# A change to a kernel

A Trainium2 kernel in Tile. Each change is traced through the code before it is run; then its result is given, and at the end why.

## The inputs

From the reference program:

~~~python
kernel_name = 'mk_cond_resid_d4_seqx_r4_d54b1c'
~~~

The reference program's inputs, by name, type and shape:

~~~text
x: float32 [8, 256, 256]
cond_256: float32 [8, 64]
mask_SxS_bk1: bool [256, 256]
L0_cond_Wq: float32 [256, 256]
L0_cond_Wk: float32 [256, 256]
L0_cond_Wv: float32 [256, 256]
L0_cond_Wo: float32 [256, 256]
L0_cond_g1w: float32 [256, 64]
L0_cond_g1b: float32 [256]
L0_cond_b1w: float32 [256, 64]
L0_cond_b1b: float32 [256]
L0_cond_g2w: float32 [256, 64]
L0_cond_g2b: float32 [256]
L0_cond_b2w: float32 [256, 64]
L0_cond_b2b: float32 [256]
L0_cond_gate_w: float32 [1024, 256]
L0_cond_hid_w: float32 [1024, 256]
L0_cond_out_w: float32 [256, 1024]
L1_cond_Wq: float32 [256, 256]
L1_cond_Wk: float32 [256, 256]
L1_cond_Wv: float32 [256, 256]
L1_cond_Wo: float32 [256, 256]
L1_cond_rms_scale: float32 [256]
L1_cond_Wc: float32 [512, 64]
L1_cond_bc: float32 [512]
L2_cond_q_right: float32 [4, 64]
L2_cond_spectral_gate: float32 [1, 1, 1, 64]
L3_cond_rms_w: float32 [256]
L3_cond_wg_W: float32 [256, 8]
L3_cond_wg_b: float32 [8]
L3_cond_gg_W: float32 [64, 8]
L3_cond_gg_b: float32 [8]
L3_cond_W1: float32 [8, 256, 512]
L3_cond_b1: float32 [8, 512]
L3_cond_W2: float32 [8, 512, 512]
L3_cond_b2: float32 [8, 512]
L3_cond_W3: float32 [8, 512, 256]
L3_cond_b3: float32 [8, 256]
~~~

## The kernel

This version passes the check below. Parts that the changes do not touch are left out, as marked.

~~~python
from contextlib import ExitStack
import concourse.bass as bass
import concourse.tile as tile
from concourse import mybir
from concourse.masks import make_identity
from concourse._compat import with_exitstack
F32 = mybir.dt.float32
I32 = mybir.dt.int32
U8 = mybir.dt.uint8
AF = mybir.ActivationFunctionType
ALU = mybir.AluOpType
AX = mybir.AxisListType
PSUM = bass.MemoryType.PSUM
P = 128
B, S, D = 8, 256, 256
C = 64
H, DH = 16, 16
HID = 1024
E, M = 8, 512
KC = D // P
GB = 2
NG = B // GB
TG = GB * S
NTG = TG // P
NT = B * S // P
NQ = S // P
# ... lines 27 to 31 left out
SL = 256
NSLOT = 2 * T // SL + E - 1
# ... lines 34 to 41 left out
def general_path(ctx: ExitStack, tc: tile.TileContext, a: dict, k_: dict):
# ... lines 43 to 56 left out
    work = phase_a.enter_context(tc.tile_pool(name="g_work", bufs=1))
    two = phase_a.enter_context(tc.tile_pool(name="g_two", bufs=2))
    ps_s = phase_a.enter_context(tc.tile_pool(name="g_ps_s", bufs=2, space=PSUM))
    ps_t = phase_a.enter_context(tc.tile_pool(name="g_ps_t", bufs=2, space=PSUM))
    ps_o = phase_a.enter_context(tc.tile_pool(name="g_ps_o", bufs=2, space=PSUM))
    ps_m = phase_a.enter_context(tc.tile_pool(name="g_ps_m", bufs=2, space=PSUM))
# ... lines 63 to 69 left out
        for kc in range(NQ):
# ... lines 71 to 94 left out
    def cond_norm(src, g, j, name):
        rstd = rstd_of(src, 1e-6, name)
        xs = work.tile([P, NTG, D], F32, tag="xs", name=f"xs_{name}")
        for t in range(NTG):
            nc.gpsimd.tensor_scalar(xs[:, t, :], src[:, t, :], rstd[:, t : t + 1], None, ALU.mult)
        xT = work.tile([P, KC, TG], F32, tag="xT", name=f"xT_{name}")
        def put(k, pt):
            for bi in range(GB):
                b = g * GB + bi
                nc.vector.tensor_scalar(
                    xT[:, k, bi * S : (bi + 1) * S], pt[:, bi * S : (bi + 1) * S],
                    aff[:, j, k, b : b + 1], aff[:, j + 1, k, b : b + 1], ALU.mult, ALU.add,
                )
        transposed(xs, name, put)
        return xT
    def plain_T(src, name):
        xT = work.tile([P, KC, TG], F32, tag="xT", name=f"xT_{name}")
        transposed(src, name, lambda k, pt: (nc.vector.tensor_copy if k else nc.scalar.copy)(xT[:, k, :], pt))
        return xT
    def attention(xT, wq, wk, wv, wo, masked, name, done):
# ... lines 115 to 127 left out
        for t0 in range(0, NTG, 2):
            pv = ps_m.tile([P, 2, D], F32, tag="mm", name=f"pv_{name}_{t0}")
            for t in range(2):
                for k in range(KC):
                    nc.tensor.matmul(
                        pv[:, t, :], xT[:, k, (t0 + t) * P : (t0 + t + 1) * P], wv[:, k, :],
                        start=k == 0, stop=k == KC - 1,
                    )
            nc.scalar.copy(v[:, t0 : t0 + 2, :], pv)
        NQ, NP = S // P, H // 2
        steps = [(bi, qc, pr) for bi in range(GB) for qc in range(NQ) for pr in range(NP)]
        st = [{} for _ in steps]
        cur = {}
        def scores(i):
            bi, qc, pr = steps[i]
            t = bi * NQ + qc
            if pr == 0:
                cur[t] = {
                    "den": two.tile([P, H], F32, tag="den", name=f"den_{name}_{t}"),
                    "low": two.tile([P, H], F32, tag="low", name=f"low_{name}_{t}"),
                }
            den, low = cur[t]["den"], cur[t]["low"]
            c, r = pr // 4, slice(32 * (pr % 4), 32 * (pr % 4) + 32)
            sc = ps_s.tile([P, 2, S], F32, tag="s", name=f"s_{name}_{i}")
            nc.tensor.matmul(
                sc, qT[r, c, t * P : (t + 1) * P], kz[r, c, :, bi * S : (bi + 1) * S], start=True, stop=True
            )
            src = sc
            if masked:
                src = two.tile([P, 2, S], F32, tag="sm", name=f"sm_{name}_{i}")
                for j in range(2):
                    nc.vector.tensor_tensor_reduce(
                        src[:, j, :], sc[:, j, :], maskb[:, qc, :], 1.0, NONE_SEEN,
                        ALU.add, ALU.min, low[:, 2 * pr + j : 2 * pr + j + 1],
                    )
            else:
                nc.vector.tensor_reduce(low[:, 2 * pr : 2 * pr + 2], sc, AX.X, ALU.min)
            pe = two.tile([P, 2, S], F32, tag="pe", name=f"pe_{name}_{i}")
            for j in range(2):
                h = 2 * pr + j
                nc.scalar.activation(
                    pe[:, j, :], src[:, j, :], AF.Exp, bias=low[:, h : h + 1], scale=-1.0,
                    accum_out=den[:, h : h + 1],
                )
            st[i]["pe"] = pe
        def turn(i):
            pe = st[i].pop("pe")
            pt = ps_t.tile([P, 2, KC, P], F32, tag="pt", name=f"ptp_{name}_{i}")
            for j in range(2):
                for k in range(S // P):
# ... lines 178 to 181 left out
        def values(i):
            bi, qc, pr = steps[i]
            t = bi * NQ + qc
            peT = st[i].pop("peT")
            if pr == 0:
                cur[t]["o"] = ps_o.tile([P, H, DH], F32, tag="o", name=f"po_{name}_{t}")
            o = cur[t]["o"]
            for j in range(2):
                h = 2 * pr + j
                for k in range(S // P):
                    nc.tensor.matmul(
                        o[:, h, :], peT[:, j, k, :], v[:, bi * NQ + k, h * DH : (h + 1) * DH],
                        start=k == 0, stop=k == S // P - 1,
                    )
            if pr == NP - 1:
                inv = two.tile([P, H], F32, tag="inv", name=f"inv_{name}_{t}")
                nc.vector.reciprocal(inv, cur[t]["den"])
                on = two.tile([P, H, DH], F32, tag="on", name=f"on_{name}_{t}")
                nc.vector.tensor_tensor(on, o, inv.unsqueeze(2).to_broadcast([P, H, DH]), ALU.mult)
                cur[t]["on"] = on
        def project(i):
# ... lines 203 to 206 left out
            on = cur.pop(t)["on"].rearrange("p h d -> p (h d)")
            pt = ps_t.tile([P, KC, P], F32, tag="pt", name=f"pto_{name}_{t}")
            for k in range(KC):
                nc.tensor.transpose(pt[:, k, :], on[:, k * P : (k + 1) * P], ident)
# ... lines 211 to 217 left out
        for i in range(n + 3):
            if i < n:
                scores(i)
            if 0 <= i - 1 < n:
                turn(i - 1)
            if 0 <= i - 2 < n:
                values(i - 2)
            if 0 <= i - 3 < n:
                project(i - 3)
    for g in range(NG):
        x = load_x(g)
        xT = cond_norm(x, g, 0, f"n1_{g}")
        y = work.tile([P, NTG, D], F32, tag="y", name=f"y_{g}")
        xy = work.tile([P, NTG, D], F32, tag="xy", name=f"xy_{g}")
# ... lines 232 to 234 left out
        attention(xT, wq0, wk0, wv0, wo0, False, f"a0_{g}", l0_done)
        yT = cond_norm(y, g, 2, f"n2_{g}")
        hT = []
        for tag, n in (("kz", 4), ("qT", 2), ("v", 2)):
            ht = work.tile([P, n, TG], F32, tag=tag, name=f"hT_{tag}_{g}")
            hT += [ht[:, c, :] for c in range(n)]
        for c in range(HID // P):
            pgt = ps_s.tile([P, TG], F32, tag="s", name=f"pgt_{g}_{c}")
            phd = ps_m.tile([P, TG], F32, tag="mm", name=f"phd_{g}_{c}")
            for ps, w in ((pgt, gate_w), (phd, hid_w)):
                for k in range(KC):
                    nc.tensor.matmul(ps, w[:, k, c * P : (c + 1) * P], yT[:, k, :], start=k == 0, stop=k == KC - 1)
            sg = two.tile([P, TG], F32, tag="sg", name=f"sg_{g}_{c}")
            nc.scalar.activation(sg, pgt, AF.Silu)
            nc.vector.tensor_tensor(hT[c], sg, phd, ALU.mult)
        x2 = work.tile([P, NTG, D], F32, tag="x2", name=f"x2_{g}")
        for t in range(NTG):
            pd = ps_m.tile([P, D], F32, tag="mm", name=f"pd_{g}_{t}")
            for c in range(HID // P):
                nc.tensor.matmul(
                    pd, hT[c][:, t * P : (t + 1) * P], out_w[:, c, :], start=c == 0, stop=c == HID // P - 1
                )
            nc.vector.tensor_tensor(x2[:, t, :], pd, xy[:, t, :], ALU.add)
        mod = two.tile([P, GB, 2 * D], F32, tag="mod", name=f"mod_{g}")
        for bi in range(GB):
            pm = ps_m.tile([P, 2 * D], F32, tag="mm", name=f"pm_{g}_{bi}")
            nc.tensor.matmul(pm, silu_b[:, g * GB + bi, :], wcT, start=True, stop=True)
# ... lines 262 to 266 left out
        xs2 = work.tile([P, NTG, D], F32, tag="xy", name=f"xs2_{g}")
        for t in range(NTG):
            nc.gpsimd.tensor_tensor(xs2[:, t, :], x2[:, t, :], mod[:, t // (S // P), :D], ALU.add)
        o1 = work.tile([P, NTG, D], F32, tag="y", name=f"o1_{g}")
        attention(
            x2T, wq1, wk1, wv1, wo1, True, f"a1_{g}", lambda t, py: nc.scalar.copy(o1[:, t, :], py)
        )
        rstd1 = rstd_of(o1, 1e-6, f"r1_{g}")
        x3 = work.tile([P, NTG, D], F32, tag="xs", name=f"x3_{g}")
        for t in range(NTG):
            om = two.tile([P, D], F32, tag="om", name=f"om_{g}_{t}")
            nc.vector.scalar_tensor_tensor(
                om, o1[:, t, :], rstd1[:, t : t + 1], mod[:, t // (S // P), D:], ALU.mult, ALU.mult
            )
            nc.vector.tensor_tensor(x3[:, t, :], om, xs2[:, t, :], ALU.add)
        x3T = plain_T(x3, f"x3_{g}")
        x4 = acc[:, g * NTG : (g + 1) * NTG, :]
        for t0 in range(0, NTG, 2):
            pr = ps_m.tile([P, 2, D], F32, tag="mm", name=f"prot_{g}_{t0}")
            for t in range(2):
                for k in range(KC):
                    nc.tensor.matmul(
                        pr[:, t, :], x3T[:, k, (t0 + t) * P : (t0 + t + 1) * P], rot_w[:, k, :D],
                        start=k == 0, stop=k == KC - 1,
                    )
            nc.vector.tensor_tensor(x4[:, t0 : t0 + 2, :], pr, x3[:, t0 : t0 + 2, :], ALU.add)
        gs = slice(g * TG, (g + 1) * TG)
        transposed(
            x4, f"x4_{g}",
            lambda k, pt: (nc.vector.tensor_copy if k else nc.scalar.copy)(x4T[:, k, gs], pt),
        )
        rstd3 = rstd_of(x4, 1e-6, f"r3_{g}")
# ... lines 299 to 305 left out
        def small(name, shape=(P, NTG, E)):
            return two.tile(list(shape), F32, tag=f"r_{name}", name=f"r_{name}_{g}")
        lg = small("lg")
        for t in range(NTG):
            nc.vector.scalar_tensor_tensor(
                lg[:, t, :], pl[:, t, :], rstd3[:, t : t + 1], gconst[:, g * GB + t // (S // P), :],
                ALU.mult, ALU.add,
            )
        def over(v):
            return v.unsqueeze(2).to_broadcast([P, NTG, E])
        row = (P, NTG)
        mx = small("mx", row)
        nc.vector.tensor_reduce(mx, lg, AX.X, ALU.max)
        ls = small("ls")
        nc.vector.tensor_tensor(ls, lg, over(mx), ALU.subtract)
        pe = small("pe")
        nc.scalar.activation(pe, ls, AF.Exp)
        sm = small("sm", row)
        nc.vector.tensor_reduce(sm, pe, AX.X, ALU.add)
        si = small("si", row)
        nc.vector.reciprocal(si, sm)
        prob = small("prob")
        nc.vector.tensor_tensor(prob, pe, over(si), ALU.mult)
        def largest(p, name):
            top = small(f"top{name}", row)
            nc.vector.tensor_reduce(top, p, AX.X, ALU.max)
            eq = small(f"eq{name}")
            nc.vector.tensor_tensor(eq, p, over(top), ALU.is_equal)
            rk = small(f"rk{name}")
            nc.vector.tensor_tensor(rk, eq, rank.unsqueeze(1).to_broadcast([P, NTG, E]), ALU.mult)
            first = small(f"first{name}", row)
            nc.vector.tensor_reduce(first, rk, AX.X, ALU.max)
            sel = small(f"sel{name}")
            nc.vector.tensor_tensor(sel, rk, over(first), ALU.is_equal)
            return sel
        sel1 = largest(prob, "1")
        rest = small("rest")
        nc.vector.scalar_tensor_tensor(rest, sel1, -2.0, prob, ALU.mult, ALU.add)
        sel2 = largest(rest, "2")
        both = small("both")
        nc.vector.tensor_tensor(both, sel1, sel2, ALU.add)
        cwg = cw[:, g * NTG : (g + 1) * NTG, :]
        nc.vector.tensor_tensor(cwg, prob, both, ALU.mult)
# ... lines 349 to 351 left out
        cwT = work.tile([E, NTG, P], F32, tag="cwT", name=f"cwT_{g}")
        nc.scalar.copy(cwT, pcw)
        for t0 in range(0, NTG, 2):
# ... lines 355 to 357 left out
            nc.vector.tensor_tensor(x4[:, t0 : t0 + 2, :], pb, x4[:, t0 : t0 + 2, :], ALU.add)
    phase_a.close()
    hp = ctx.enter_context(tc.tile_pool(name="g_hp", bufs=2))
    wexp = ctx.enter_context(tc.tile_pool(name="g_wexp", bufs=2))
    ps_h = ctx.enter_context(tc.tile_pool(name="g_ps_h", bufs=5, space=PSUM))
    ps_e = ctx.enter_context(tc.tile_pool(name="g_ps_e", bufs=3, space=PSUM))
    def hidden(src, w, off, n_in, boff, e, g, name):
        h = hp.tile([P, MC, TG], F32, tag=name, name=f"{name}_{e}_{g}")
        for c in range(MC):
            ph = ps_h.tile([P, TG], F32, tag="h", name=f"p{name}_{e}_{g}_{c}")
            for k in range(n_in):
                o = off + k * M + c * P
                nc.tensor.matmul(ph, w[:, o : o + P], src(k), start=k == 0, stop=k == n_in - 1)
            bias = w[:, boff + c : boff + c + 1]
            nc.vector.tensor_scalar(h[:, c, :], ph, bias, 0.0, ALU.add, ALU.max)
        return h
    for e in range(E):
        w = wexp.tile([P, WROW], F32, tag="w", name=f"gw_{e}")
        nc.sync.dma_start(out=w, in_=a["experts"][e])
        for g in range(NG):
# ... lines 378 to 380 left out
            for t0 in range(0, NTG, 2):
                po = ps_e.tile([P, 2, D], F32, tag="e", name=f"pe_{e}_{g}_{t0}")
# ... lines 383 to 399 left out
def block_kernel(ctx: ExitStack, tc: tile.TileContext, a: dict, out: bass.AP):
# ... lines 401 to 403 left out
    const = ctx.enter_context(tc.tile_pool(name="const", bufs=1))
    dram = ctx.enter_context(tc.tile_pool(name="dram", bufs=1, space=bass.MemoryType.DRAM))
    plan = ctx.enter_context(tc.tile_pool(name="plan", bufs=1))
    tokens = dram.tile([T + SL, D], F32, tag="tokens", name="tokens")
    tokens_r = tokens[0:T, :].rearrange("(q p) c -> p q c", p=P)
    slots = dram.tile([TABLE, 4], I32, tag="slots", name="slots")
    def load(eng, ap, shape, name, dtype=F32):
        t = const.tile(shape, dtype, tag=name, name=name)
        eng.dma_start(out=t, in_=ap)
        return t
    def load_w(eng, name, rows, cols):
        return load(eng, a[name].rearrange("(k p) o -> p k o", p=P), [P, rows // P, cols], name)
    phase_a = ctx.enter_context(ExitStack())
    work = phase_a.enter_context(tc.tile_pool(name="work", bufs=2))
    ps_s = phase_a.enter_context(tc.tile_pool(name="ps_s", bufs=1, space=PSUM))
    ps_o = phase_a.enter_context(tc.tile_pool(name="ps_o", bufs=1, space=PSUM))
    ps_m = phase_a.enter_context(tc.tile_pool(name="ps_m", bufs=3, space=PSUM))
    def load_x(b):
        xt = work.tile([P, NQ, D], F32, tag="x", bufs=3, name=f"x_{b}")
# ... lines 423 to 436 left out
    for n, layer in enumerate(("a0", "a1", "a1")):
        va_bufs[layer].append(const.tile([P, NQ, H, 2, DH], F32, tag=f"va{n}", name=f"va{n}"))
    nc.gpsimd.memset(va_bufs["a0"][0], 1.0)
    invs = const.tile([P, 2 * B * NQ, H], F32, tag="invs", name="invs")
    xs_in = {0: load_x(0), 1: load_x(1)}
    condT = const.tile([P, B], F32, tag="condT", name="condT")
    nc.scalar.dma_start(out=condT[0:C, :], in_=a["condT"])
    nc.scalar.dma_start(out=condT[C:P, :], in_=a["condT"])
    aff_w = work.tile([C, 4, D], F32, tag="pe", bufs=3, name="aff_w")
# ... lines 446 to 460 left out
    maskT8 = load(nc.gpsimd, a["maskT"].rearrange("(q p) k -> p q k", p=P), [P, NQ, S], "maskT8", U8)
# ... lines 462 to 474 left out
    def rsqrt(pool, s, n, scale, eps, name):
        def t(part):
            return pool.tile([P, n], F32, tag=f"rq_{part}{name if pool is const else n}", name=f"rq_{part}_{name}")
        v, y, p = t("v"), t("y"), t("p")
        nc.vector.tensor_scalar(v, s, scale, eps, ALU.mult, ALU.add)
        nc.vector.tensor_scalar(y.bitcast(I32), v.bitcast(I32), -0.5, float(0x5F3759DF), ALU.mult, ALU.add)
        for _ in range(3):
# ... lines 482 to 485 left out
    aff = const.tile([P, 4, KC, B], F32, tag="aff", name="aff")
    for j in range(4):
        pa = ps_m.tile([P, KC, B], F32, tag="m", name=f"paff_{j}")
# ... lines 489 to 497 left out
    before = const.tile([P, P], F32, tag="before", name="before")
# ... lines 499 to 501 left out
    seenT = const.tile([P, NQ, S], F32, tag="seenT", name="seenT")
    tanh_c = const.tile([C, B], F32, tag="tanh_c", name="tanh_c")
    half_c = const.tile([C, B], F32, tag="half_c", name="half_c")
    silu_c = const.tile([C, B], F32, tag="silu_c", name="silu_c")
    silu_b = const.tile([C, B, P], F32, tag="silu_b", name="silu_b")
    wgs = const.tile([P, KC, E], F32, tag="wgs", name="wgs")
    gb_b = const.tile([P, E], F32, tag="gb_b", name="gb_b")
    gconst = const.tile([P, B, E], F32, tag="gconst", name="gconst")
# ... lines 510 to 515 left out
    def unit(src, n, name):
        sq = const.tile([P, n], F32, tag=f"sq_{name}", name=f"sq_{name}")
        nc.vector.tensor_tensor(sq, src, src, ALU.mult)
# ... lines 519 to 522 left out
        nc.vector.tensor_scalar(pm[:, 0, :], src[:, 0:4], inv, None, ALU.mult)
        nc.vector.tensor_scalar(pm[:, 1, :], pm[:, 0, :], -1.0, None, ALU.mult)
        return pm
    def set_up_condition():
        nc.vector.tensor_scalar(seenT, maskT8, -1.0, 1.0, ALU.mult, ALU.add)
        nc.scalar.activation(tanh_c, condT[0:C, :], AF.Tanh, scale=0.5)
        nc.vector.tensor_scalar(half_c, condT[0:C, :], 0.5, None, ALU.mult)
        nc.vector.scalar_tensor_tensor(silu_c, tanh_c, 1.0, half_c, ALU.add, ALU.mult)
        nc.vector.tensor_copy(silu_b, silu_c.unsqueeze(2).to_broadcast([C, B, P]))
        for va in va_bufs["a1"]:
            nc.gpsimd.memset(va, 1.0)
        yield
    def set_up_slots():
        blank = work.tile([P, TABLE // P, 4], I32, tag="oS", name="blank")
        nc.gpsimd.memset(blank, 0)
        slot_no = work.tile([P, TABLE // P], I32, tag="xT", bufs=3, name="slot_no")
        nc.gpsimd.iota(slot_no, [[1, TABLE // P]], base=0, channel_multiplier=TABLE // P)
        nc.vector.tensor_scalar(blank[:, :, 0], slot_no, SL - 1, T, ALU.bitwise_and, ALU.bitwise_or)
        nc.gpsimd.dma_start(out=slots.rearrange("(p j) c -> p j c", p=P), in_=blank)
        zero = work.tile([P, SL // P, D], F32, tag="xs", name="zero")
        nc.gpsimd.memset(zero, 0.0)
        for o in (tokens, out):
            nc.gpsimd.dma_start(out=o[T : T + SL, :].rearrange("(q p) c -> p q c", p=P), in_=zero)
        nc.gpsimd.memset(ones, 1.0)
        nc.gpsimd.affine_select(
            before, ones, [[1, P]], ALU.is_gt, 0.0, base=0, channel_multiplier=-1
        )
        nc.gpsimd.iota(regi, [[REGION, E]], base=0, channel_multiplier=0)
        nc.vector.tensor_copy(region, regi)
        nc.gpsimd.memset(seen[:, 0, :], 0.0)
        yield
    def set_up_router():
        cond_b = work.tile([C, B, P], F32, tag="hT", bufs=1, name="cond_b")
        nc.vector.tensor_copy(cond_b, condT[0:C, :].unsqueeze(2).to_broadcast([C, B, P]))
        for k in range(KC):
            nc.vector.tensor_scalar(wgs[:, k, :], wg[:, k, :], rmsw[:, k : k + 1], None, ALU.mult)
        nc.vector.tensor_tensor(gb_b, wgb_b, ggb_b, ALU.add)
        pg = ps_m.tile([P, B, E], F32, tag="m", name="pgconst")
        for b in range(B):
            nc.tensor.matmul(pg[:, b, :], cond_b[:, b, :], ggw, start=True, stop=True)
        nc.vector.tensor_tensor(gconst, pg, gb_b.unsqueeze(1).to_broadcast([P, B, E]), ALU.add)
        yield
    def set_up_rotation():
        lq = unit(condT, B, "l")
# ... lines 567 to 581 left out
        for m in range(4):
            dst = rot if m == 0 else tmp
            nc.vector.tensor_tensor(
                dst,
                lm[:, :, m : m + 1].to_broadcast([P, 4, 4]),
                rm[:, m : m + 1, :].to_broadcast([P, 4, 4]),
# ... lines 588 to 592 left out
        for k in range(KC):
            for h in range(2):
                r = slice(h * C, (h + 1) * C)
                i = 2 * k + h
                for j in range(4):
                    nc.vector.tensor_scalar(
                        rot_w[r, k, j * C : (j + 1) * C], ident[r, r], rotg[r, j, i : i + 1], None, ALU.mult
                    )
        prt = ps_m.tile([P, KC, D], F32, tag="m", name="prt")
        for k in range(KC):
            for o in range(KC):
                nc.tensor.transpose(prt[:, o, k * P : (k + 1) * P], rot_w[:, k, o * P : (o + 1) * P], ident)
        rotT = work.tile([P, KC, D], F32, tag="on", bufs=1, name="rotT")
        nc.vector.tensor_copy(rotT, prt)
        prg = ps_m.tile([P, KC, E], F32, tag="m", name="prg")
        for k in range(KC):
            for o in range(KC):
                nc.tensor.matmul(
                    prg[:, k, :], rotT[:, o, k * P : (k + 1) * P], wgs[:, o, :], start=o == 0, stop=o == KC - 1
                )
        nc.vector.tensor_tensor(rot_w[:, :, D:], prg, wgs, ALU.add)
        yield
    def wt(tag, shape, name, bufs=None):
        return work.tile(shape, F32, tag=tag, bufs=bufs or 2, name=name)
    def bank(name, shape=(P, 2, S)):
        return ps_m.tile(list(shape), F32, tag="m", name=name)
    def rstd_of(src, eps, name):
        ss = wt("ss", [P, NQ], f"ss_{name}")
        for t in range(NQ):
            junk = wt("junk", [P, D], f"junk_{name}_{t}")
            nc.scalar.activation(junk, src[:, t, :], AF.Square, accum_out=ss[:, t : t + 1])
        return rsqrt(work, ss, NQ, 1.0 / D, eps, name)
    def flipped(src, name):
        pt = bank(f"pt_{name}", (P, KC, S))
        for k in range(KC):
# ... lines 628 to 646 stand in the diff
        for c in range(KC):
            for k in range(KC):
                nc.tensor.matmul(
                    pp[:, c, :], w[:, k, c * P : (c + 1) * P], xT[:, k, :], start=k == 0, stop=k == KC - 1
                )
        return pp
    def qkv(xT, wq, wk, wv, name):
        n = len(va_bufs[name[:2]])
        qz = wt(f"qz{n}", [P, KC, 2, S], f"qz_{name}", n)
        kT = wt(f"kT{n}", [P, KC, S], f"kT_{name}", n)
        pk = project(xT, wk, f"pk_{name}")
        nc.scalar.copy(kT, pk)
        yield
        pq = project(xT, wq, f"pq_{name}")
        for j in range(2):
            nc.vector.tensor_scalar(qz[:, :, j, :], pq, par[:, j : j + 1], None, ALU.mult)
        yield
        va = va_bufs[name[:2]][turns[name[:2]] % len(va_bufs[name[:2]])]
        turns[name[:2]] += 1
        pv = bank(f"pv_{name}", (P, NQ, D))
        for t in range(NQ):
            for k in range(KC):
                nc.tensor.matmul(
                    pv[:, t, :], xT[:, k, t * P : (t + 1) * P], wv[:, k, :], start=k == 0, stop=k == KC - 1
                )
        nc.scalar.copy(va[:, :, :, 0, :], pv.rearrange("p t (h d) -> p t h d", d=DH))
        yield
        return qz, kT, va
# ... lines 675 to 712 stand in the diff
            for c in range(KC):
                for qd in range(2):
                    nc.tensor.transpose(pt[:, c, qd, :], oS[:, c, qd, t * P : (t + 1) * P], ident)
            ph = pt.rearrange("p c q (h a d) -> p (c q h) a d", a=2, d=DH)
            inv = invs[:, at + t, :]
            nc.vector.reciprocal(inv, ph[:, :, 1, 0])
            nc.vector.tensor_tensor(
                on[:, t, :].rearrange("p (h d) -> p h d", d=DH), ph[:, :, 0, :],
                inv.unsqueeze(2).to_broadcast([P, H, DH]), ALU.mult,
            )
            yield
        pt = flipped(on, f"on_{name}")
        oT = wt("oT", [P, KC, S], f"oT_{name}")
        nc.scalar.copy(oT, pt)
        yield
        return oT
    def outward(oT, wo, name):
        y = bank(name, (P, NQ, D))
        for t in range(NQ):
            for k in range(KC):
                nc.tensor.matmul(
                    y[:, t, :], oT[:, k, t * P : (t + 1) * P], wo[:, k, :], start=k == 0, stop=k == KC - 1
# ... lines 735 to 746 stand in the diff
        x = s.pop("x")
        oT = yield from attention(s.pop("qkv"), False, f"a0_{b}", 2 * b * NQ)
        py = outward(oT, wo0, f"py_{b}")
        y = wt("y", [P, NQ, D], f"y_{b}")
        xy = wt("xy", [P, NQ, D], f"xy_{b}")
# ... lines 752 to 762 stand in the diff
            ph = bank(f"ph_{b}_{c}")
            for ps, w in ((pg, gate_w), (ph, hid_w)):
                for j in range(2):
# ... lines 766 to 784 stand in the diff
        pm = bank(f"pm_{b}", (P, 2 * D))
        nc.tensor.matmul(pm, silu_b[:, b, :], wcT, start=True, stop=True)
        nc.vector.tensor_tensor(mod, pm, bc_b, ALU.add)
        nc.vector.scalar_tensor_tensor(mod[:, D:], mod[:, D:], 1.0, rs_b, ALU.add, ALU.mult)
        xs2 = wt("xs2", [P, NQ, D], f"xs2_{b}")
        nc.gpsimd.tensor_tensor(xs2, x2, mod[:, :D].unsqueeze(1).to_broadcast([P, NQ, D]), ALU.add)
        s["mod"], s["xs2"] = mod, xs2
        yield
        pt = flipped(x2, f"x2_{b}")
        x2T = wt("xT", [P, KC, S], f"x2T_{b}", 3)
        nc.scalar.copy(x2T, pt)
        yield
        s["qkv"] = yield from qkv(x2T, wq1, wk1, wv1, f"a1_{b}")
    def second_attention(b):
        s = state[b]
        oT = yield from attention(s.pop("qkv"), True, f"a1_{b}", (2 * b + 1) * NQ)
        py = outward(oT, wo1, f"py1_{b}")
        o1 = wt("o1", [P, NQ, D], f"o1_{b}", 1)
        nc.vector.tensor_copy(o1, py)
        rstd = rstd_of(o1, 1e-6, f"r1_{b}")
        mod, xs2 = s.pop("mod"), s.pop("xs2")
        x3 = wt("x3", [P, NQ, D], f"x3_{b}")
        for t in range(NQ):
            om = wt("om", [P, D], f"om_{b}_{t}")
# ... lines 809 to 811 left out
        yield
    groups = {}
    def rotate(b):
        s = state[b]
        g, bi = divmod(b, GB)
        x3 = s.pop("x3")
        pt = flipped(x3, f"x3_{b}")
        x3T = wt("x3T", [P, KC, S], f"x3T_{b}", 1)
        nc.scalar.copy(x3T, pt)
        yield
        if bi == 0:
            groups[g] = wt("x4", [P, NTG, D], f"x4_{g}", 1), wt("raw", [P, NTG, E], f"raw_{g}")
        x4, raw = groups[g]
        for t in range(NQ):
            tt = bi * NQ + t
            pr = bank(f"pr_{b}_{t}", (P, D + E))
            for k in range(KC):
# ... lines 829 to 838 stand in the diff
        for t in range(NTG):
            junk = wt("junk", [P, D], f"junk_r3_{g}_{t}")
            nc.scalar.activation(junk, x4[:, t, :], AF.Square, accum_out=ss[:, t : t + 1])
        rstd3 = rsqrt(work, ss, NTG, 1.0 / D, 1e-6, f"r3_{g}")
        def small(name, shape=(P, NTG, E)):
            return work.tile(list(shape), F32, tag=f"r_{name}", name=f"r_{name}_{g}")
        lg = small("lg")
        for t in range(NTG):
            nc.vector.scalar_tensor_tensor(
                lg[:, t, :], raw[:, t, :], rstd3[:, t : t + 1], gconst[:, g * GB + t // (S // P), :],
                ALU.mult, ALU.add,
            )
        def over(v):
            return v.unsqueeze(2).to_broadcast([P, NTG, E])
        row = (P, NTG)
        mx = small("mx", row)
        nc.vector.tensor_reduce(mx, lg, AX.X, ALU.max)
        ls = small("ls")
        nc.vector.tensor_tensor(ls, lg, over(mx), ALU.subtract)
        pe = small("pe")
        nc.scalar.activation(pe, ls, AF.Exp)
        sm = small("sm", row)
        nc.vector.tensor_reduce(sm, pe, AX.X, ALU.add)
        si = small("si", row)
        nc.vector.reciprocal(si, sm)
        prob = small("prob")
        nc.vector.tensor_tensor(prob, pe, over(si), ALU.mult)
        def largest(p, name):
            top = small(f"top{name}", row)
            nc.vector.tensor_reduce(top, p, AX.X, ALU.max)
            eq = small(f"eq{name}")
            nc.vector.tensor_tensor(eq, p, over(top), ALU.is_equal)
            rk = small(f"rk{name}")
            nc.vector.tensor_tensor(rk, eq, rank.unsqueeze(1).to_broadcast([P, NTG, E]), ALU.mult)
            first = small(f"first{name}", row)
            nc.vector.tensor_reduce(first, rk, AX.X, ALU.max)
            sel = small(f"sel{name}")
            nc.vector.tensor_tensor(sel, rk, over(first), ALU.is_equal)
            return sel, top
        sel1, w1 = largest(prob, "1")
        rest = small("rest")
        nc.vector.scalar_tensor_tensor(rest, sel1, -2.0, prob, ALU.mult, ALU.add)
        sel2, w2 = largest(rest, "2")
        both = small("both")
        nc.vector.tensor_tensor(both, sel1, sel2, ALU.add)
# ... lines 884 to 893 stand in the diff
            mine = small(f"mine{n}")
            nc.vector.tensor_tensor(mine, place, sel, ALU.mult)
            pos = small(f"pos{n}", row)
            nc.vector.tensor_reduce(pos, mine, AX.X, ALU.add)
            posi = work.tile([P, NTG], I32, tag=f"posi{n}", name=f"posi{n}_{g}")
            nc.vector.tensor_copy(posi, pos)
            rec = work.tile([P, NTG, 4], I32, tag=f"rec{n}", name=f"rec{n}_{g}")
            nc.gpsimd.iota(rec[:, :, 0], [[P, NTG]], base=g * TG, channel_multiplier=1)
            nc.gpsimd.memset(rec[:, :, 2:4], 0)
            nc.vector.tensor_copy(rec.bitcast(F32)[:, :, 1], w)
            for t in range(NTG):
                sc = nc.gpsimd.indirect_dma_start(
                    out=slots, out_offset=bass.IndirectOffsetOnAxis(ap=posi[:, t : t + 1], axis=0),
                    in_=rec[:, t, :], in_offset=None,
                )
                for other in scatters:
                    tc.declare_no_dep(sc.ins, other.ins, reason="rows differ")
                scatters.append(sc)
        cwg = small("cw")
        nc.vector.tensor_tensor(cwg, prob, both, ALU.mult)
        pcw = ps_m.tile([E, NTG, P], F32, tag="m", name=f"pcw_{g}")
        for t in range(NTG):
# ... lines 916 to 921 stand in the diff
                nc.tensor.matmul(pb[:, t, :], cwT[:, t0 + t, :], b3, start=True, stop=True)
            nc.vector.tensor_tensor(x4[:, t0 : t0 + 2, :], pb, x4[:, t0 : t0 + 2, :], ALU.add)
        nc.sync.dma_start(out=out_r[:, g * NTG : (g + 1) * NTG, :], in_=x4)
        yield
    def side_by_side(*gens):
        gens = [g for g in gens if g is not None]
        while gens:
            for g in list(gens):
                try:
                    next(g)
                except StopIteration:
                    gens.remove(g)
    def chain(*gens):
        for g in gens:
            yield from g
# ... lines 937 to 952 stand in the diff
    good = plan.tile([P, 1], F32, tag="good", name="good")
    flat = invs.rearrange("p b h -> p (b h)")
    nc.vector.tensor_scalar(low, flat, INV_LOW, None, ALU.is_gt)
    nc.vector.scalar_tensor_tensor(low, flat, INV_HIGH, low, ALU.is_lt, ALU.mult)
    nc.vector.tensor_reduce(good, low, AX.X, ALU.add)
    pf = ps_m.tile([P, 1], F32, tag="m", name="pf")
    nc.tensor.matmul(pf, ones, good, start=True, stop=True)
    bad = plan.tile([1, 1], I32, tag="bad", name="bad")
    nc.vector.tensor_scalar(bad, pf[0:1, :], -1.0, float(P * 2 * B * NQ * H), ALU.mult, ALU.add)
    pc = ps_m.tile([P, E], F32, tag="m", name="pcount")
    nc.tensor.matmul(pc, ones, seen[:, NT, :], start=True, stop=True)
    def row(name, shape, dtype=F32):
        return plan.tile([1] + list(shape), dtype, tag=name, name=name)
    def iota_row(name, n, step, base=0):
        ti = row(f"{name}i", [n], I32)
        nc.gpsimd.iota(ti, [[step, n]], base=base, channel_multiplier=0)
        tf = row(name, [n])
# ... lines 970 to 974 left out
    count = row("count", [E])
    nc.vector.tensor_copy(count, pc[0:1, :])
    more = row("more", [E, NJ])
    nc.vector.tensor_tensor(
        more, count.unsqueeze(2).to_broadcast([1, E, NJ]), full.unsqueeze(1).to_broadcast([1, E, NJ]), ALU.is_gt
    )
    nt = row("nt", [E])
    nc.vector.tensor_reduce(nt, more, AX.X, ALU.add)
    end = row("end", [E])
# ... lines 984 to 986 left out
    used = row("used", [1], I32)
    nc.vector.tensor_copy(used, end[:, E - 1 : E])
    gap = row("gap", [E])
    nc.vector.tensor_scalar(gap, nt, -float(SL), float(REGION), ALU.mult, ALU.add)
    past = row("past", [NSLOT, E])
    nc.vector.tensor_tensor(
        past, tno.unsqueeze(2).to_broadcast([1, NSLOT, E]), end.unsqueeze(1).to_broadcast([1, NSLOT, E]), ALU.is_ge
    )
    te = row("te", [NSLOT])
    nc.vector.tensor_reduce(te, past, AX.X, ALU.add)
    skip = row("skip", [NSLOT, E])
    nc.vector.tensor_tensor(skip, past, gap.unsqueeze(1).to_broadcast([1, NSLOT, E]), ALU.mult)
    start = row("start", [NSLOT])
    nc.vector.tensor_reduce(start, skip, AX.X, ALU.add)
    first = row("first", [NSLOT])
    nc.vector.scalar_tensor_tensor(first, tno, float(SL), start, ALU.mult, ALU.add)
    todo = row("todo", [2, NSLOT], I32)
    nc.vector.tensor_scalar(todo[:, 0, :], te, float(E - 1), None, ALU.min)
    nc.vector.tensor_scalar(todo[:, 1, :], first, float(DUMMY), None, ALU.min)
    phase_a.close()
    moe = ctx.enter_context(ExitStack())
    wexp = moe.enter_context(tc.tile_pool(name="wexp", bufs=WB))
# ... lines 1009 to 1012 left out
    hp = moe.enter_context(tc.tile_pool(name="hp", bufs=2))
    tp = moe.enter_context(tc.tile_pool(name="tp", bufs=4))
    ps_x = moe.enter_context(tc.tile_pool(name="ps_x", bufs=2, space=PSUM))
    ps_h = moe.enter_context(tc.tile_pool(name="ps_h", bufs=4, space=PSUM))
    ps_e = moe.enter_context(tc.tile_pool(name="ps_e", bufs=2, space=PSUM))
    NQ2 = SL // P
    st = [dict() for _ in range(NSLOT)]
    def records(n):
        f = nc.sync.value_load(todo[0:1, 1, n : n + 1], min_val=0, max_val=DUMMY)
        rec = tp.tile([P, NQ2, 4], I32, tag="rec", bufs=10, name=f"trec_{n}")
# ... lines 1023 to 1027 left out
    def gather(n):
        rec = st[n]["rec"]
        xg = tp.tile([P, NQ2, D], F32, tag="xg", name=f"xg_{n}")
        for q in range(NQ2):
# ... lines 1032 to 1036 left out
    def flip(n):
        xg = st[n].pop("xg")
        pt = ps_x.tile([P, KC, SL], F32, tag="x", name=f"ptx_{n}")
        for k in range(KC):
            for q in range(NQ2):
                nc.tensor.transpose(pt[:, k, q * P : (q + 1) * P], xg[:, q, k * P : (k + 1) * P], ident)
        xt = hp.tile([P, KC, SL], F32, tag="xt", name=f"xt_{n}")
        nc.vector.tensor_copy(xt, pt)
        st[n]["xt"] = xt
    def hidden(n, src, n_in, off, boff, name):
        w = st[n]["w"]
# ... lines 1048 to 1063 stand in the diff
        w, h2, rec = st[n].pop("w"), st[n].pop("h2"), st[n].pop("rec")
        po = ps_e.tile([P, NQ2, D], F32, tag="e", name=f"pe_{n}")
        y = tp.tile([P, NQ2, D], F32, tag="y", name=f"ye_{n}")
        for q in range(NQ2):
            for k in range(MC):
                o = W1C + W2C + k * D
# ... lines 1070 to 1075 stand in the diff
            else:
                nc.vector.tensor_scalar(y[:, q, :], po[:, q, :], wt, None, ALU.mult)
        for q in range(NQ2):
            ad = nc.gpsimd.indirect_dma_start(
                out=out, out_offset=bass.IndirectOffsetOnAxis(ap=rec[:, q, 0:1], axis=0),
                in_=y[:, q, :], in_offset=None, compute_op=ALU.add,
            )
            if q:
                tc.declare_no_dep(ad.ins, adds[-1].ins, reason="one expert's tokens differ")
            adds.append(ad)
    def run(n0, n1):
        with tc.manual_schedule(engines={mybir.EngineType.PE}):
# ... lines 1088 to 1093 left out
            for n in range(n0, n1 + 1):
# ... lines 1095 to 1099 left out
                if n < n1:
                    hidden(n, st[n].pop("xt"), KC, 0, W1C + W2C + W3C, "h1")
# ... lines 1102 to 1105 left out
                if n < n1:
                    hidden(n, st[n].pop("h1"), MC, W1C, W1C + W2C + W3C + MC, "h2")
    AHEAD = 3
    tiles_used = nc.values_load(used[0:1, 0:1], min_val=0, max_val=NSLOT)
    flag = nc.values_load(bad[0:1, 0:1], min_val=0, max_val=P * 2 * B * NQ * H)
# ... lines 1111 to 1121 left out
def kernel(**inputs):
    import numpy as np
    import concourse.bacc as bacc
    from concourse.bass_utils import run_bass_kernel_spmd
# ... lines 1126 to 1166 left out
    return r.results[0]["out_0"][:T].reshape(B, S, D)
~~~

## The check

Each version is built for the chip and then run in the instruction-level simulator with its race detector on. The run must end, and the outputs must be finite and agree with the reference within bounds. A version can fail by a data race, a semaphore race, a deadlock, NaN or inf, wrong values, a read of memory that it has not written, or a refusal by the build. The simulator fills memory that was never written with NaN and refuses most reads of bytes that still belong to an earlier tile. Tile gives a tile its slot at its first write; tiles of one tag take their slots in the order in which the code first writes them, while other ready work may be reordered; a deadlock over slots is found when the kernel is built.

## Change 1, to the kernel above

~~~diff
--- before.py
+++ after.py
@@ -628,19 +628,19 @@
             for t in range(NQ):
                 nc.tensor.transpose(pt[:, k, t * P : (t + 1) * P], src[:, t, k * P : (k + 1) * P], ident)
         return pt
-    def cond_norm(src, b, j, name):
+    def normed(src, name):
         rstd = rstd_of(src, 1e-6, name)
         xs = wt("xs", [P, NQ, D], f"xs_{name}")
         for t in range(NQ):
             nc.gpsimd.tensor_scalar(xs[:, t, :], src[:, t, :], rstd[:, t : t + 1], None, ALU.mult)
-        yield
+        return xs
+    def conditioned(xs, b, j, name):
         pt = flipped(xs, name)
         xT = wt("xT", [P, KC, S], f"xT_{name}", 3)
         for k in range(KC):
             nc.vector.tensor_scalar(
                 xT[:, k, :], pt[:, k, :], aff[:, j, k, b : b + 1], aff[:, j + 1, k, b : b + 1], ALU.mult, ALU.add
             )
-        yield
         return xT
     def project(xT, w, name):
         pp = bank(name)
@@ -675,38 +675,47 @@
     def attention(ops, masked, name, at):
         qz, kT, va = ops
         oS = wt("oS", [P, KC, 2, S], f"oS_{name}")
-        for c in range(KC):
-            pes = []
-            for kc in range(NQ):
-                sc = ps_s.tile([P, 4, 2, S], F32, tag="s", name=f"s_{name}_{c}_{kc}")
-                for j in range(4):
-                    r = slice(32 * j, 32 * j + 32)
+        rounds = [(c, kc) for c in range(KC) for kc in range(NQ)]
+        pes, os = {}, {}
+        def scores(c, kc):
+            sc = ps_s.tile([P, 4, 2, S], F32, tag="s", name=f"s_{name}_{c}_{kc}")
+            for j in range(4):
+                r = slice(32 * j, 32 * j + 32)
+                nc.tensor.matmul(sc[:, j], kT[r, c, kc * P : (kc + 1) * P], qz[r, c], start=True, stop=True)
+            pe = wt("pe", [P, 4, 2, S], f"pe_{name}_{c}_{kc}", 3)
+            nc.scalar.activation(pe, sc, AF.Exp)
+            if masked:
+                for j, eng in ((slice(0, 3), nc.vector), (slice(3, 4), nc.gpsimd)):
+                    n = j.stop - j.start
+                    eng.tensor_tensor(
+                        pe[:, j], pe[:, j],
+                        seenT[:, kc, :].unsqueeze(1).unsqueeze(1).to_broadcast([P, n, 2, S]), ALU.mult,
+                    )
+            pes[c, kc] = pe
+        def values(c, kc):
+            if kc == 0:
+                os[c] = ps_o.tile([P, 2, S], F32, tag="o", name=f"o_{name}_{c}")
+            pe = pes.pop((c, kc))
+            for qd in range(2):
+                for i in range(4):
                     nc.tensor.matmul(
-                        sc[:, j], kT[r, c, kc * P : (kc + 1) * P], qz[r, c], start=True, stop=True
+                        os[c][32 * i : 32 * i + 32, qd, :],
+                        va[:, kc, 8 * c + 4 * qd + i].rearrange("p a d -> p (a d)"),
+                        pe[:, 2 * qd + i // 2, i % 2, :],
+                        start=kc == 0 and qd == 0, stop=kc == NQ - 1 and qd == 1,
                     )
-                pe = wt("pe", [P, 4, 2, S], f"pe_{name}_{c}_{kc}", 3)
-                nc.scalar.activation(pe, sc, AF.Exp)
-                if masked:
-                    for j, eng in ((slice(0, 3), nc.vector), (slice(3, 4), nc.gpsimd)):
-                        n = j.stop - j.start
-                        eng.tensor_tensor(
-                            pe[:, j], pe[:, j],
-                            seenT[:, kc, :].unsqueeze(1).unsqueeze(1).to_broadcast([P, n, 2, S]), ALU.mult,
-                        )
-                pes.append(pe)
-                yield
-            o = ps_o.tile([P, 2, S], F32, tag="o", name=f"o_{name}_{c}")
-            for qd in range(2):
-                for kc in range(NQ):
-                    for i in range(4):
-                        nc.tensor.matmul(
-                            o[32 * i : 32 * i + 32, qd, :],
-                            va[:, kc, 8 * c + 4 * qd + i].rearrange("p a d -> p (a d)"),
-                            pes[kc][:, 2 * qd + i // 2, i % 2, :],
-                            start=kc == 0, stop=kc == NQ - 1,
-                        )
-            nc.scalar.copy(oS[:, c], o)
+            if kc == NQ - 1:
+                nc.scalar.copy(oS[:, c], os.pop(c))
+        n = len(rounds)
+        scores(*rounds[0])
+        yield
+        for i in range(1, n):
+            scores(*rounds[i])
             yield
+            values(*rounds[i - 1])
+        yield
+        values(*rounds[n - 1])
+        yield
         on = wt("on", [P, NQ, D], f"on_{name}", 1)
         for t in range(NQ):
             pt = bank(f"po_{name}_{t}", (P, KC, 2, P))
@@ -735,12 +744,16 @@
                 )
         return y
     state = [dict() for _ in range(B)]
-    def first(b):
+    def first_norm(b):
         s = state[b]
         s["x"] = xs_in.pop(b)
         if b + 2 < B:
             xs_in[b + 2] = load_x(b + 2)
-        xT = yield from cond_norm(s["x"], b, 0, f"n1_{b}")
+        s["xs"] = normed(s["x"], f"n1_{b}")
+    def first(b):
+        s = state[b]
+        xT = conditioned(s.pop("xs"), b, 0, f"n1_{b}")
+        yield
         s["qkv"] = yield from qkv(xT, wq0, wk0, wv0, f"a0_{b}")
     def first_attention(b):
         s = state[b]
@@ -752,11 +765,12 @@
         nc.vector.tensor_tensor(y, py, x, ALU.add)
         nc.gpsimd.tensor_tensor(xy, y, x, ALU.add)
         s["xy"] = xy
-        yield
-        s["yT"] = yield from cond_norm(y, b, 2, f"n2_{b}")
+        s["xs"] = normed(y, f"n2_{b}")
+        yield
     def swiglu(b):
         s = state[b]
-        yT = s.pop("yT")
+        yT = conditioned(s.pop("xs"), b, 2, f"n2_{b}")
+        yield
         hT = wt("hT", [P, HID // P, S], f"hT_{b}", 1)
         for c in range(0, HID // P, 2):
             pg = bank(f"pg_{b}_{c}")
@@ -766,19 +780,22 @@
                     for k in range(KC):
                         o = (c + j) * P
                         nc.tensor.matmul(ps[:, j, :], w[:, k, o : o + P], yT[:, k, :], start=k == 0, stop=k == KC - 1)
-            th = wt("th", [P, 2, S], f"th_{b}_{c}")
-            nc.scalar.activation(th, pg, AF.Tanh, scale=0.5)
-            sg = wt("sg", [P, 2, S], f"sg_{b}_{c}")
-            nc.vector.scalar_tensor_tensor(sg, th, 1.0, pg, ALU.add, ALU.mult)
-            nc.vector.tensor_tensor(hT[:, c : c + 2, :], sg, ph, ALU.mult)
-            yield
+                if ps is pg:
+                    th = wt("th", [P, 2, S], f"th_{b}_{c}")
+                    nc.scalar.activation(th, pg, AF.Tanh, scale=0.5)
+                    sg = wt("sg", [P, 2, S], f"sg_{b}_{c}")
+                    nc.vector.scalar_tensor_tensor(sg, th, 1.0, pg, ALU.add, ALU.mult)
+                else:
+                    nc.vector.tensor_tensor(hT[:, c : c + 2, :], sg, ph, ALU.mult)
+                yield
         pd = bank(f"pd_{b}", (P, NQ, D))
         for t in range(NQ):
             for c in range(HID // P):
                 nc.tensor.matmul(
                     pd[:, t, :], hT[:, c, t * P : (t + 1) * P], out_w[:, c, :], start=c == 0, stop=c == HID // P - 1
                 )
-            yield
+                if c % 4 == 3:
+                    yield
         x2 = wt("x2", [P, NQ, D], f"x2_{b}", 1)
         nc.vector.scalar_tensor_tensor(x2, pd, 0.5, s.pop("xy"), ALU.mult, ALU.add)
         mod = wt("mod", [P, 2 * D], f"mod_{b}")
@@ -829,10 +846,11 @@
                 nc.tensor.matmul(pr, x3T[:, k, t * P : (t + 1) * P], rot_w[:, k, :], start=k == 0, stop=k == KC - 1)
             nc.vector.tensor_tensor(x4[:, tt, :], pr[:, :D], x3[:, t, :], ALU.add)
             nc.vector.tensor_copy(raw[:, tt, :], pr[:, D:])
-        yield
         if bi == GB - 1:
-            yield from route(g, *groups.pop(g))
+            route(g, *groups.pop(g))
+        yield
     scatters = []
+    routed = {}
     def route(g, x4, raw):
         nc.sync.dma_start(out=tokens_r[:, g * NTG : (g + 1) * NTG, :], in_=x4)
         ss = wt("ss4", [P, NTG], f"ss_r3_{g}")
@@ -884,10 +902,15 @@
         for t in range(NTG):
             tt = g * NTG + t
             nc.vector.tensor_tensor(seen[:, tt + 1, :], seen[:, tt, :], both[:, t, :], ALU.add)
+        routed[g] = x4, prob, both, sel1, sel2, w1, w2, small
+    def place_choices(g):
+        x4, prob, both, sel1, sel2, w1, w2, small = routed.pop(g)
+        row = (P, NTG)
         pk = ps_m.tile([P, NTG, E], F32, tag="m", name=f"pk_{g}")
         for t in range(NTG):
             nc.tensor.matmul(pk[:, t, :], before, both[:, t, :], start=True, stop=False)
             nc.tensor.matmul(pk[:, t, :], ones, seen[:, g * NTG + t, :], start=False, stop=True)
+        yield
         place = small("place")
         nc.vector.tensor_tensor(place, pk, region.unsqueeze(1).to_broadcast([P, NTG, E]), ALU.add)
         for n, sel, w in ((0, sel1, w1), (1, sel2, w2)):
@@ -916,6 +939,7 @@
             nc.tensor.transpose(pcw[:, t, :], cwg[:, t, :], ident)
         cwT = work.tile([E, NTG, P], F32, tag="cwT", bufs=1, name=f"cwT_{g}")
         nc.scalar.copy(cwT, pcw)
+        yield
         for t0 in range(0, NTG, 2):
             pb = ps_m.tile([P, 2, D], F32, tag="m", name=f"pb_{g}_{t0}")
             for t in range(2):
@@ -937,16 +961,22 @@
     def of(f, b):
         return f(b) if 0 <= b < B else iter(())
     phase_a.enter_context(tc.manual_schedule(engines={mybir.EngineType.PE}))
+    def group_of(b):
+        return place_choices(b // GB) if b >= 0 and b % GB == GB - 1 else iter(())
+    first_norm(0)
     side_by_side(first(0))
-    for i in range(B + 3):
+    for i in range(B + 4):
+        if i + 1 < B:
+            first_norm(i + 1)
         side_by_side(
             chain(of(first_attention, i), of(second_attention, i - 2)),
             chain(
                 set_up_condition() if i == 0 else iter(()),
+                group_of(i - 4),
+                of(rotate, i - 3),
                 of(swiglu, i - 1),
                 of(first, i + 1),
                 chain(set_up_slots(), set_up_router(), set_up_rotation()) if i == 0 else iter(()),
-                of(rotate, i - 3),
             ),
         )
     low = plan.tile([P, 2 * B * NQ * H], F32, tag="low", name="low")
@@ -1048,16 +1078,18 @@
         h = hp.tile([P, MC, SL], F32, tag=name, name=f"{name}_{n}")
         for c0 in range(0, MC, 2):
             ph = ps_h.tile([P, 2, SL], F32, tag="h", name=f"p{name}_{n}_{c0}")
-            for j in range(2):
-                c = c0 + j
+            for c in (c0, c0 + 1):
                 for k in range(n_in):
                     o = off + k * M + c * P
-                    nc.tensor.matmul(ph[:, j, :], w[:, o : o + P], src[:, k, :], start=k == 0, stop=k == n_in - 1)
+                    nc.tensor.matmul(
+                        ph[:, c - c0, :], w[:, o : o + P], src[:, k, :], start=k == 0, stop=k == n_in - 1
+                    )
+            for c in (c0, c0 + 1):
                 bias = w[:, boff + c : boff + c + 1]
-                if j:
-                    nc.scalar.activation(h[:, c, :], ph[:, j, :], AF.Relu, bias=bias)
+                if c % 2:
+                    nc.scalar.activation(h[:, c, :], ph[:, c - c0, :], AF.Relu, bias=bias)
                 else:
-                    nc.vector.tensor_scalar(h[:, c, :], ph[:, j, :], bias, 0.0, ALU.add, ALU.max)
+                    nc.vector.tensor_scalar(h[:, c, :], ph[:, c - c0, :], bias, 0.0, ALU.add, ALU.max)
         st[n][name] = h
     adds = []
     def give(n):
@@ -1070,6 +1102,7 @@
                 nc.tensor.matmul(
                     po[:, q, :], h2[:, k, q * P : (q + 1) * P], w[:, o : o + D], start=k == 0, stop=k == MC - 1
                 )
+        for q in range(NQ2):
             wt = rec.bitcast(F32)[:, q, 1:2]
             if q:
                 nc.scalar.activation(y[:, q, :], po[:, q, :], AF.Copy, scale=wt)
~~~

### Trace

1. The hunks, in order.
 - `cond_norm` splits into `normed` (tag "xs", bufs 2, no yield) and `conditioned` (tag "xT", bufs 3, no yield).
 - `attention` becomes software pipelined. `scores` uses `ps_s` (8 KiB, four banks) and "pe" (3 bufs); `values` uses `ps_o` (one bank), with new start flags and new yield points.
 - `first` gains a separate `first_norm`; `first_attention` ends in `normed`; `swiglu` begins with `conditioned`.
 - `swiglu` yields after `pg` and after `ph`, and every four matmuls of `pd`.
 - `rotate` calls `route` plainly; the rest moves into the generator `place_choices`.
 - The driver loop has B + 4 trips, `first_norm(i + 1)` up front, and a new order in the second chain.
 - `hidden` and `give` reorder evacuation against matmuls.

2. New start flags in `values`. Is the qd = 1 half of the bank accumulated properly? `o` is 2 x 256 x 4 = 2048 bytes, one bank. At kc 0, qd 0, each i starts in its own 32-partition quadrant, which clears the bits there. At kc 0, qd 1, start is false, the bits are clear and the matmul overwrites. At kc 1 both halves add. The Trainium skill's PSUM page states this: first_mm clears bank times quadrant, and a matmul without it overwrites where the bit is clear. `start=kc == 0 and qd == 0` is sound.

3. Slots in `attention`. Rounds are (0,0), (0,1), (1,0), (1,1). `ps_s` has one buffer: scores(i) waits for Exp of i - 1, which needs no later PE work. At most two "pe" tiles wait at once against 3 slots. `os[0]` is copied to `oS` inside values(1), before values(2) first writes `os[1]`. No cycle here.

4. Is `route` still a generator, so that the plain call would do nothing? Its body, from `nc.sync.dma_start(out=tokens_r...` to `routed[g] = ...`, holds no yield, so it runs. `place_choices` receives x4, prob, both, sel1, sel2, w1, w2 and small, and sets `row` itself. Groups run at i = 5, 7, 9, 11; `range(B + 4)` reaches 11. "x4" has bufs 1: x4 of group g+1 is first written in `rotate` at i = 2g+5, behind `group_of` in the same chain. Closed by that chain order.

5. Tag "xs". In trip i, n2 of i-1 and n1 of i+1 occupy both slots; n2 of i is written at about A's tenth step, after `conditioned` has read n2 of i-1 near the start of `swiglu`. Trip 0: `zero` is first written after `first(1)` has flipped n1_1. Slots suffice. The x load of b + 2 waits for x of b - 1, whose last reader needs no later x.

6. The yield counts have changed, so shared buffers that are not rotated deserve a check. `va` is such a buffer: `va_bufs[layer].append(const.tile(...))` over ("a0", "a1", "a1") gives "a0" one entry. The creation of the dictionary is in a left-out line, but only `va_bufs["a0"][0]` gets its ones, so one entry is what the printed lines support. `qkv` picks `va_bufs[...][turns % len]`, so every batch of layer 0 writes the same tile. Being one tile, its accesses are ordered as the code writes them; there is no second slot to keep the older contents. Does the write for batch 1 come after the last read for batch 0?

7. Trip i = 0, first chain (A), which steps ahead of the second (B) in each pass of `side_by_side`:
 - pass 1: scores(0,0)
 - pass 2: scores(0,1)
 - pass 3: values(0,0), scores(1,0)
 - pass 4: values(0,1), scores(1,1)
 - pass 5: values(1,0), then the yield after the loop
 - pass 6: values(1,1), copy to `oS`

8. Trip i = 0, second chain:
 - pass 1: `set_up_condition`, one yield
 - pass 2: `group_of(-4)`, `rotate(-3)` and `swiglu(-1)` are empty; `first(1)` runs `conditioned` and yields
 - pass 3: `pk`, `kT` copy
 - pass 4: `pq`, `qz`
 - pass 5: `pv`, then `nc.scalar.copy(va[:, :, :, 0, :], ...)`
 
 So the copy of batch 1's values into `va` stands in pass 5, and values(1,1) of batch 0, which reads `va[:, 1, 8 .. 15]`, stands in pass 6. The read follows the overwrite in program order.

9. Was this closed before? The old `cond_norm` had two yields, so the sequence was pass 2 norm, pass 3 flip, pass 4 pk, pass 5 pq, pass 6 pv. The old A did its c = 1 values in pass 6, ahead of B in the same pass. The removed yield moved the write one pass earlier, while the pipelining leaves the last read in pass 6.

10. Could `qz` and `kT` suffer too? They are pool tiles with bufs 1, so batch 1's copies wait for the release after scores(1,1) in pass 4. In PE order `pk` (pass 3), `pq` (pass 4) and `pv` (pass 5) take three "m" banks; A asks for none until pass 7. PE gets past pass 4, the copies drain, and no deadlock forms. The `va` copy waits for values(1,0), and values(1,1) waits for the copy: ordered, so no race is reported.

11. Later trips: `swiglu(i - 1)` precedes `first(i + 1)` in B and takes well over six passes, so `va` is rewritten after A's sixth. Layer 1 has two `va` buffers. Only batch 0 is hit.

12. Size of the error: in batch 0, heads 8 to 15, keys 128 to 255 are weighted with batch 1's values. The ones columns stay 1, so `invs` is right and `bad` does not send the run to `general_path`. The numbers are finite and flow through y, the later layers and routing.

13. Remaining hunks. `swiglu`: `pg` is fully read before its yield, and `ph` takes its bank at its first matmul. `pd` holds one bank over four yields, leaving two for A. `hidden` and `give` only move evacuation behind both halves' matmuls; same addresses, each group finished by its own stop.

14. Weighing: the `va` overwrite is certain under the dependency order, is not a race, and nothing else found stops the run. The forecast is finite but wrong values in batch 0. The remaining doubt is the left-out creation of `va_bufs` and the width of the bounds.

Verdict before the run: it gives wrong values (chance of passing: 7 in 100).

### Result

The version deadlocked.

~~~text
DeadlockException: Deadlock detected!
Tile x_3_257 (needed by I-258, InstDMACopy from kernel.py::423) is waiting for a slot of tag 'x' of pool 'work' (bufs=3); all of that tag's slots are held by x_0_96, x_1_98, x_2_204.
Tile rec0_2_4093 (needed by I-4094, InstIota from kernel.py::924) is waiting for a slot of tag 'rec0' of pool 'work' (bufs=2); all of that tag's slots are held by rec0_0_2295, rec0_1_3291.
Tile rec1_2_4115 (needed by I-4116, InstIota from kernel.py::924) is waiting for a slot of tag 'rec1' of pool 'work' (bufs=2); all of that tag's slots are held by rec1_0_2317, rec1_1_3313.
Tile rotT_530 (needed by I-531, InstTensorCopy from kernel.py::606) is waiting for a slot of tag 'on' of pool 'work' (bufs=1); all of that tag's slots are held by on_a0_0_397.
If the tiles on a line above must be live at the same time, raise bufs= for their tag or give some of them another tag.
  line 1197, in kernel: with tile.TileContext(nc) as tc:
~~~

## Trying a fix

The `rotT` line is the knot. `rotT` waits for tag "on" (bufs=1), held by `on_a0_0`. The removed norm yield puts `first(1)` in passes 2 to 5 of trip 0, so slots, router and rotation follow in passes 6, 7 and 8. `on_a0_0` is filled in passes 7 and 8 and flipped in pass 9. PE keeps code order: the `prg` matmuls need `rotT`, whose slot needs the flip queued behind them. The lines for `x_3`, `rec0_2` and `rec1_2` are likely fallout: `x_0` has its last reader in pass 10. Rotation must follow the flip. A yield in `first` before `conditioned` supplies that and also cures the `va` overwrite of step 8; a second buffer for "on" would leave that overwrite.

~~~diff
--- before.py
+++ after.py
@@ -753,4 +753,5 @@
     def first(b):
         s = state[b]
+        yield
         xT = conditioned(s.pop("xs"), b, 0, f"n1_{b}")
         yield
~~~

Rotation moves to pass 9, where the first chain has already issued the flip, so PE can free "on" before `prg` waits. The `va` copy moves to pass 6, behind values(1,1). No tile grows; `xs` of batch 1 lives one pass longer, still ahead of `zero` in pass 7. Later trips only gain a pass after `swiglu`. Left-out yields or tags, and a fault hidden by the deadlock, are the remaining doubts; a pass is likely. Chance of passing: 86 in 100.

The patched version passed the check.

The run confirms that the cycle is gone and the outputs agree; it was not run on a chip. The patch cures the fault for the check and keeps every hunk, giving up one pass of earlier start for what follows in the second chain. "Rotation must follow the flip" is too strong: another tag, or rotation before `on_a0_0`, would also break this cycle. The `va` cure rests on the left-out creation of `va_bufs` and was not tested alone.

## Why change 1 failed

A one-slot tag shared by two interleaved chains needs the PE reads that release the earlier tile to stand before the PE work that depends on the later one, because `manual_schedule` on PE keeps the code order. The rule comes from the code and the message.

Before the change nothing but the pass count protected these lines: the two yields of `cond_norm` put rotation in pass 9, where the first chain steps first and has already issued its `flipped`. Both tiles were safe in one slot by that single pass.

On a chip. The build stops while the instructions are being ordered, so no program exists and nothing reaches a chip.

The trace in hindsight. Step 8 ended its pass table at `pv` in pass 5 and never placed the three set-up generators that follow `first(1)`. Step 5 looked at `zero` in tag "xs", but no step looked at the tag of `rotT`. Step 9 found the lost yield and applied it to `va` only. Three more rows of the table, set against pass 9 for the first chain's flip, would have shown the cycle in printed lines.

Step 14's "nothing else found stops the run" therefore rested on an unfinished count. Step 10's "no deadlock forms" goes no further than the `qkv` banks it examined.

The `va` overwrite of steps 6 to 9 survives a recount, given one "a0" buffer as the printed lines suggest. Its effect was not run, since the build stops first. In the patched version the copy stands in pass 6, behind the first chain's last read of the same pass.

To carry over. When a change adds, removes or moves yields in interleaved generators under a fixed PE order, recount the passes to the end of every chain. For each tag that the chains share, find the earlier tile whose slot a later tile must reuse; with one slot it is the tile just before. Where PE reads release that tile, check that they stand before the PE work that needs the later one.
